# A change to a kernel

A Trainium2 kernel in raw Bass. Each change is traced through the code before it is run; then its result is given, and at the end why.

## The reference

~~~python
import numpy as np
import jax
import jax.numpy as jnp
def _softmax(x, axis=-1):
    return jax.nn.softmax(x, axis=axis)
def _gelu(x):
    return jax.nn.gelu(x, approximate=True)
def _silu(x):
    return jax.nn.silu(x)
def _sigmoid(x):
    return jax.nn.sigmoid(x)
def _layernorm(x, axis=-1, eps=1e-05):
    m = jnp.mean(x, axis=axis, keepdims=True)
    v = jnp.var(x, axis=axis, keepdims=True)
    return (x - m) / jnp.sqrt(v + eps)
def _scatter_add(tgt, idx, src, axis=0):
    return tgt.at[idx].add(src)
def _segment_sum(src, seg, n):
    return jax.ops.segment_sum(src, seg, n)
kernel_name = 'mk_rec_standalone_d1_rec_r8_120f6f'
def setup_inputs(seed: int=0):
    np.random.seed(seed)
    _w = jnp.asarray
    def _rec_inputs():
        import jax
        import jax.numpy as jnp
        _rk = jax.random.key(seed)
        r_x = -0.000611745 + 1.00059 * jax.random.normal(jax.random.fold_in(_rk, 1), (2048, 39, 16), jnp.float32)
        return r_x
    r_x = _rec_inputs()
    def _L0_rec_setup():
        import jax, jax.numpy as jnp
        import numpy as np
        key = jax.random.key(seed)
        k1, k2, k3 = jax.random.split(key, 3)
        B, M, D = (512, 39, 16)
        H = [128, 128]
        x = jax.random.normal(k1, (B, M, D), dtype=jnp.float32)
        W0 = jax.random.normal(k2, (1, M * M, H[0]), dtype=jnp.float32) * 0.05
        W1 = jax.random.normal(k3, (1, M * H[0], H[1]), dtype=jnp.float32) * 0.05
        return {'x': x, 'W0': W0, 'W1': W1}
    _L0_rec_all = _L0_rec_setup()
    _L0_rec_in = {k: v for k, v in _L0_rec_all.items() if k in ('W0', 'W1')}
    del _L0_rec_all
    return {'r_x': r_x, 'L0_rec_W0': _L0_rec_in['W0'], 'L0_rec_W1': _L0_rec_in['W1']}
def reference(r_x, L0_rec_W0, L0_rec_W1):
    import jax
    import jax.numpy as jnp
    def _L0_rec_ref(x, W0, W1):
        import jax, jax.numpy as jnp
        import numpy as np
        m = x.shape[1]
        x0 = x
        xk = x
        outs = []
        for W in (W0, W1):
            Hk = xk.shape[1]
            Hn = W.shape[-1]
            Wr = W.reshape(m, Hk, Hn)
            xk = jnp.einsum('bid,bjd,ijh->bhd', x0, xk, Wr)
            outs.append(xk)
        result = jnp.concatenate(outs, axis=1)
        return jnp.sum(result, axis=-1)
    y = _L0_rec_ref(r_x, L0_rec_W0, L0_rec_W1)
    return y
_drawn_inputs = setup_inputs
def setup_inputs(seed=0):
    import zlib
    import numpy as np
    out = dict(_drawn_inputs(seed))
    spreads = {}
    factors = {}
    for name, (base, spread) in spreads.items():
        noise = np.random.default_rng([zlib.crc32(name.encode()), seed]).standard_normal(out[name].shape)
        drawn = base * np.exp(spread * noise) if base else spread * noise
        out[name] = jnp.asarray(drawn.astype(out[name].dtype))
    for name, factor in factors.items():
        out[name] = (out[name] * factor).astype(out[name].dtype)
    return out
~~~

## The kernel

This version passes the check below.

~~~python
from contextlib import ExitStack
import numpy as np
import concourse.bass as bass
from concourse import mybir
F32 = mybir.dt.float32
F32R = mybir.dt.float32r
ALU = mybir.AluOpType
COPY = mybir.ActivationFunctionType.Copy
SQUARE = mybir.ActivationFunctionType.Square
P = 128
B, M, D = 2048, 39, 16
H = 128
GC = 512
NG = B * D // GC
NT = 6
FULL = NT
TILES = NT + 1
HALF = M // 3
PLACE = {0: 0, 2: 1, 3: 2, 4: 3, 5: 4}
BOTH_RIGHT = 1
NR = len(PLACE)
PARTS = (slice(0, 2), slice(2, 4), slice(4, 5))
PART_OF = {0: 0, BOTH_RIGHT: 0, 2: 0, 3: 1, 4: 1, 5: 2}
STARS = (3, 4, 5)
LEFT = range(18, 30)
PICKED = range(14, 34)
SUB = 32
LO_ROW = 2 * SUB
NQ = GC // P
BQ = P // D
GB = GC // D
MI = M + 1
CB = 8
NB = CB * GC // D
NCH = NG // CB
IB = MI // CB
CP = CB // 2
DVE_PROD = (0, 2, 3, 5)
DVE_LOW = (0, 2, 3)
POOL_PROD = (1, 4)
POOL_LOW = (1, 4, 5)
PSUM_F = {0: 0, 2: 1, 3: 0}
BEFORE_IN_F = {0: (-1, 3), 2: (-1, 2), 3: (0, 0)}
SBUF_F = {5: 0, 1: 1, 4: 2}
ORDER = (*range(NT), FULL, FULL)
HIGH = (0, 1, 2, 4, 3, 5)
HIGH_FIRST = (0, 1, 2, 3, 4, 5)
NU = len(PARTS)
W0_PART = 4
W0_FROM = {0: 1, W0_PART: 2, FULL: 3}
NW = 4
EARLY = 1
PIECES = -(-M // NW)
W1_SLOT = 6
WARM = 9
def rows_of(s, late):
    if s > CB:
        return range(0) if late else range(M - 1, M)
    cut = IB * (s - 1) + (EARLY if s > 1 else 0)
    return range(cut, min(IB * s, M - 1)) if late else range(IB * (s - 1), cut)
def piece(p):
    return slice(NW * p, min(NW * p + NW, M))
def pieces_before(row):
    return min(-(-row // NW), PIECES)
def triples():
    def point(x, i):
        return HALF * (i % 3) + x % HALF
    yield from ((point(x, 0), point(x, 1), point(x, 2)) for x in range(HALF))
    for x in range(HALF):
        for y in range(x + 1, HALF):
            for i in range(3):
                yield point(x, i), point(y, i), point((x + y) * (HALF + 1) // 2, i + 1)
def labels():
    system = list(triples())
    whole = {k * len(system) // P for k in range(P)}
    count = [0] * M
    rows = []
    for triple in (system[k] for k in sorted(whole)):
        apex = min(triple, key=lambda v: (count[v], v))
        count[apex] += 1
        rows.append((apex, *(v for v in triple if v != apex)))
    pairs = [(t[k], t[l]) for n, t in enumerate(system) if n not in whole
             for k, l in ((0, 1), (0, 2), (1, 2))]
    pairs += [(i, i) for i in range(M) if i not in LEFT]
    cap = [len(STARS) * c for c in count]
    held = {v: [] for v in range(M)}
    def settle(pair, tried):
        for v in pair:
            if v in tried:
                continue
            tried.add(v)
            if len(held[v]) < cap[v]:
                held[v].append(pair)
                return True
            for other in held[v]:
                if settle(other, tried):
                    held[v].remove(other)
                    held[v].append(pair)
                    return True
        return False
    for pair in pairs:
        assert settle(pair, set())
    out = []
    for apex, b, c in rows:
        out.append((apex, b, c, *(sum(held[apex].pop()) - apex for _ in STARS)))
    return np.array(out)
def pair_slots(of):
    for m, row in enumerate(of.tolist()):
        for t, k in PLACE.items():
            yield t, m, row[0], row[1 + k]
        yield BOTH_RIGHT, m, row[1 + PLACE[0]], row[1 + PLACE[2]]
def left_rows(u):
    n = len(PICKED)
    for k, i in enumerate(LEFT):
        yield SUB * u + PICKED.index(i), i, "high"
        yield SUB * u + n + k, i, "weight's low"
        yield LO_ROW + SUB * u + PICKED.index(i), i, "low"
def build(nc, xa, xb, xd, xpairs, w0a, w0b, w1, ident, out):
    with ExitStack() as ctx:
        def sb(name, shape, dt=F32):
            return ctx.enter_context(nc.sbuf_tensor(name, shape, dt))
        def ps(name, shape):
            return ctx.enter_context(nc.psum_tensor(name, shape, F32))
        def sem(name):
            return ctx.enter_context(nc.semaphore(name))
        w0h = sb("w0h", [P, NT, H], F32R)
        w0l = sb("w0l", [P, NT, H], F32R)
        w0q = sb("w0q", [P, 2, H], F32R)
        w1h = sb("w1h", [P, M, H], F32R)
        w1l = sb("w1l", [P, M, H], F32R)
        gh = sb("gh", [P, MI * NB], F32R)
        gl = sb("gl", [P, MI * NB], F32R)
        xs = sb("xs", [P, 2, GC])
        xr = sb("xr", [P, 2, NR, GC])
        xp = sb("xp", [P, GC])
        sq = sb("sq", [P, GC], F32R)
        fs = sb("fs", [P, len(SBUF_F), GC])
        fh = sb("fh", [P, NT, GC], F32R)
        fl = sb("fl", [P, NT, GC], F32R)
        x1 = sb("x1", [P, GC])
        x1th = sb("x1th", [P, NQ, H], F32R)
        x1tl = sb("x1tl", [P, NQ, H], F32R)
        xdr = sb("xdr", [P, 2, 2, NQ, MI])
        xdhl = sb("xdhl", [P, 2, 2, NQ, 2, MI], F32R)
        xbd = sb("xbd", [P, 2, BQ, NQ, 2, MI], F32R)
        w1r = sb("w1r", [P, NW, H])
        outs = sb("outs", [P, 2, NB])
        idn = sb("idn", [P, P])
        acc = ps("acc", [P, GC])
        fin = ps("fin", [P, GC])
        pg = ps("pg", [P, 2, GC])
        turn = ps("turn", [P, GC])
        xl = ps("xl", [P, GC])
        fp = ps("fp", [P, 2, GC])
        outs_as_w = outs[:, :, :].rearrange("p a b -> p (a b)").rearrange("p (t h) -> p t h", h=H)
        w0a_raw = [xr[:, 1, NR - 1, :].rearrange("p (t h) -> p t h", h=H),
                   w1r[:, :, :]]
        w0b_raw = [outs_as_w, x1[:, :].rearrange("p (t h) -> p t h", h=H)]
        ident_in = sem("ident_in")
        w0_sum = sem("w0_sum")
        w0_high = sem("w0_high")
        w0_ready = sem("w0_ready")
        xbd_zero = sem("xbd_zero")
        w1_in = sem("w1_in")
        w1_high = sem("w1_high")
        w1_ready = sem("w1_ready")
        w1_ready_dve = sem("w1_ready_dve")
        xs_in = [sem("xs_in0"), sem("xs_in1")]
        xr_in = [[sem(f"xr_in{u}{s}") for s in range(2)] for u in range(NU)]
        xp_in = sem("xp_in")
        xl_ready = sem("xl_ready")
        sq_high = sem("sq_high")
        sq_ready = sem("sq_ready")
        xd_in = [sem("xd_in0"), sem("xd_in1")]
        xd_high = sem("xd_high")
        xd_low = sem("xd_low")
        xbd_in = [sem("xbd_in0"), sem("xbd_in1")]
        prod_dve = sem("prod_dve")
        prod_pool = sem("prod_pool")
        high_done = sem("high_done")
        low_dve = sem("low_dve")
        low_pool = sem("low_pool")
        main_done = sem("main_done")
        x1_ready = sem("x1_ready")
        turned = sem("turned")
        x1t_high = sem("x1t_high")
        x1t_low = sem("x1t_low")
        g_done = sem("g_done")
        g_high = sem("g_high")
        g_low = sem("g_low")
        fin_done = sem("fin_done")
        out1_ready = sem("out1_ready")
        out2_ready = sem("out2_ready")
        outs_dma = sem("outs_dma")
        w0a_in = [sem("w0a_in0"), sem("w0a_in1")]
        w0b_in = [outs_dma, sem("w0b_in1")]
        def halves(p):
            a, b = piece(p).start, piece(p).stop
            cut = (a + b + 1) // 2
            return slice(a, cut), slice(cut, b)
        def w1_raw(p):
            return w1r[:, 0:piece(p).stop - piece(p).start, :]
        def tile_n(g, t):
            return TILES * g + t + 1
        def nth_of(tiles, g, t):
            return len(tiles) * g + tiles.index(t) + 1
        def nth(j, gi):
            return CB // 2 * j + gi // 2 + 1
        def f_at(t):
            return fp[:, PSUM_F[t], :] if t in PSUM_F else fs[:, SBUF_F[t], :]
        def wait_product(eng, g, t):
            if t in POOL_PROD:
                eng.wait_ge(prod_pool, nth_of(POOL_PROD, g, t))
            else:
                eng.wait_ge(prod_dve, nth_of(DVE_PROD, g, t))
        def wait_high(eng, g, t):
            eng.wait_ge(high_done, nth_of(HIGH if g else HIGH_FIRST, g, t))
        def wait_low(eng, g, t):
            if t in POOL_LOW:
                eng.wait_ge(low_pool, nth_of(POOL_LOW, g, t))
            else:
                eng.wait_ge(low_dve, nth_of(DVE_LOW, g, t))
        def g_at(g_buf, odd, gi, q):
            bs = slice(q * BQ, (q + 1) * BQ)
            if odd:
                return g_buf.rearrange("p (m i b) -> p m i b", m=CB, b=GB)[:, gi % CB, :, bs]
            return g_buf.rearrange("p (u m r b) -> p m u r b", u=CB, m=CB, b=GB)[:, gi % CB, :, :, bs]
        def g_row(g_buf, odd, i):
            if odd:
                return g_buf.rearrange("p (m i b) -> p i m b", m=CB, b=GB)[:, i, :, :]
            return g_buf.rearrange("p (u m r b) -> p u r m b", u=CB, m=CB, b=GB)[:, i // IB, i % IB, :, :]
        def x1t_at(g):
            if g == NG - 1:
                return [part[:, 0, :].rearrange("p (q h) -> p q h", h=H) for part in (fh, fl)]
            return x1th, x1tl
        def g_bank(g, q):
            if g == NG - 1:
                return (fp[:, 0, :], fp[:, 1, :], xl[:, :], acc[:, :])[q]
            return pg[:, q % 2, :]
        def g_psum(g, odd, q):
            rows = g_bank(g, q).rearrange("p (b i) -> p b i", b=BQ)[:, :, 0:MI]
            if odd:
                return rows.rearrange("p b i -> p i b")
            return rows.rearrange("p b (u r) -> p u r b", r=IB)
        block = ctx.enter_context(nc.Block())
        @block.sync
        def _(sp):
            def load_x(j, gi):
                sp.dma_start(xs[:, gi % 2, :], xa[CB * j + gi]).then_inc(xs_in[gi % 2], 16)
            def load_right(j, gi, u):
                sp.dma_start(xr[:, gi % 2, PARTS[u], :], xb[CB * j + gi][:, PARTS[u], :])\
                  .then_inc(xr_in[u][gi % 2], 16)
            def load_pair(pn):
                sp.dma_start(xp[:, :], xpairs[pn]).then_inc(xp_in, 16)
            def load_xd(g):
                sp.dma_start(xdr[:, g % 2, :, :, :], xd[g]).then_inc(xd_in[g % 2], 16)
            def w0a_load(k):
                sp.dma_start(w0a_raw[k], w0a[:, W0_PART * k:W0_PART * k + W0_PART, :]).then_inc(w0a_in[k], 16)
            def w0b_load(k):
                sp.dma_start(w0b_raw[k], w0b[:, W0_PART * k:W0_PART * k + W0_PART, :]).then_inc(w0b_in[k], 16)
            def w1_load(p):
                if p:
                    sp.wait_ge(w1_ready, p)
                    sp.wait_ge(w1_ready_dve, p)
                else:
                    sp.wait_ge(w0_ready, 3)
                sp.dma_start(w1_raw(p), w1[:, piece(p), :]).then_inc(w1_in, 16)
            def blocks(g, gi, first):
                if first and gi < 2:
                    sp.wait_ge(xbd_zero, 1)
                else:
                    sp.wait_ge(g_done, NQ * (g - 1))
                if first and gi == 0:
                    sp.wait_ge(main_done, 1)
                s = gi % 2
                for b in range(0, BQ, 2):
                    rows = slice(D * b, D * b + 2 * D)
                    sp.dma_start(xbd[rows, s, b:b + 2, :, :, :].rearrange("p b q s i -> p (b q s i)").bitcast(F32),
                                 xdhl[rows, s, :, :, :, :].rearrange("p b q s i -> p (b q s i)").bitcast(F32))\
                      .then_inc(xbd_in[s], 16)
            def send(c):
                sp.wait_ge(out1_ready, c + 1)
                sp.wait_ge(out2_ready, c + 1)
                sp.dma_start(out[c], outs[:, :, :]).then_inc(outs_dma, 16)
            def send_half(c, k):
                sp.wait_ge((out1_ready, out2_ready)[k], c + 1)
                sp.dma_start(out[c][:, k, :], outs[:, k, :]).then_inc(outs_dma, 16)
            def chunk(j, first, second, last):
                for gi in range(CB):
                    g = CB * j + gi
                    more2 = not (last and gi + 2 >= CB)
                    more3 = not (last and gi + 3 >= CB)
                    if more3:
                        wait_product(sp, g + 1, 4)
                        wait_product(sp, g + 1, 2)
                        load_x(j, gi + 3)
                        load_right(j, gi + 3, 0)
                    blocks(g, gi, first)
                    if gi % 2 == 0 and more2:
                        sp.wait_ge(sq_ready, CP * j + gi // 2 + 1)
                        load_pair(CP * j + gi // 2 + 1)
                    if more3:
                        wait_product(sp, g + 1, 3)
                        load_right(j, gi + 3, 1)
                    if more3:
                        wait_product(sp, g + 1, 5)
                        load_right(j, gi + 3, 2)
                    if not (last and gi + 1 >= CB):
                        sp.wait_ge(xd_low, g + 2)
                    if more3:
                        load_xd(g + 3)
                    if (first or second) and 0 <= g + 1 - W1_SLOT < PIECES:
                        w1_load(g + 1 - W1_SLOT)
                    if gi == 2 and not (first or second):
                        send(j - 2)
            load_x(0, 0)
            load_right(0, 0, 0)
            w0a_load(0)
            w0b_load(0)
            load_right(0, 0, 1)
            load_right(0, 0, 2)
            w0a_load(1)
            w0b_load(1)
            load_pair(0)
            load_x(0, 1)
            load_right(0, 1, 0)
            load_right(0, 1, 1)
            load_xd(0)
            sp.wait_ge(w0_ready, 1)
            load_right(0, 1, 2)
            sp.dma_start(idn[:, :], ident).then_inc(ident_in, 16)
            load_xd(1)
            wait_product(sp, 0, 4)
            wait_product(sp, 0, 2)
            load_x(0, 2)
            load_right(0, 2, 0)
            wait_product(sp, 0, 3)
            load_right(0, 2, 1)
            wait_product(sp, 0, 5)
            load_right(0, 2, 2)
            sp.wait_ge(xd_low, 1)
            load_xd(2)
            chunk(0, True, False, False)
            chunk(1, False, True, False)
            for j in range(2, NCH - 1):
                chunk(j, False, False, False)
            chunk(NCH - 1, False, False, True)
            send(NCH - 2)
            send_half(NCH - 1, 0)
            send_half(NCH - 1, 1)
            sp.wait_ge(outs_dma, 16 * (NCH + 2))
        @block.tensor
        def _(pe):
            def main(j, gi, t, fresh):
                g = CB * j + gi
                if t == 0 and not fresh:
                    pe.wait_ge(x1_ready, g)
                if fresh and t in W0_FROM:
                    pe.wait_ge(w0_ready, W0_FROM[t])
                if t == FULL:
                    if gi % 2 == 0:
                        pe.wait_ge(sq_ready, CP * j + gi // 2 + 1)
                    nc.tensor.matmul(acc[:, :], w0q[:, gi % 2, :], sq[:, :], start=False, stop=True)\
                      .then_inc(main_done, 1)
                    return
                wait_high(pe, g, t)
                wait_low(pe, g, t)
                nc.tensor.matmul(acc[:, :], w0h[:, t, :], fh[:, t, :], start=t == 0, stop=False)
                nc.tensor.matmul(acc[:, :], w0l[:, t, :], fh[:, t, :], start=False, stop=False)
                nc.tensor.matmul(acc[:, :], w0h[:, t, :], fl[:, t, :], start=False, stop=False)\
                  .then_inc(main_done, 1)
            def fill_turn(g, fresh):
                pe.wait_ge(x1_ready, g + 1)
                if fresh:
                    pe.wait_ge(ident_in, 16)
                else:
                    pe.wait_ge(x1t_low, g)
                for q in range(NQ):
                    last = nc.tensor.transpose(turn[:, q * H:(q + 1) * H], x1[:, q * P:(q + 1) * P], idn[:, :])
                last.then_inc(turned, 1)
            def warm_up():
                pe.wait_ge(xbd_zero, 1)
                zeros = xbd[:, 0, :, :, :, :].rearrange("p b q s i -> p (b q s i)")
                for _ in range(WARM):
                    nc.tensor.matmul(acc[:, :], zeros[:, 0:H], zeros[:, 0:GC], start=True, stop=True)
            def g_tile(j, gi, q, fresh):
                g = CB * j + gi
                s = gi % 2
                if q == 0:
                    pe.wait_ge(x1t_low, g + 1)
                    pe.wait_ge(xbd_in[s], 16 * (BQ // 2) * nth(j, gi))
                if g < NG - 1 and not (fresh and q < 2):
                    pe.wait_ge(g_low, NQ * g + q - 1)
                o = g_bank(g, q).rearrange("p (b i) -> p b i", b=BQ)[:, :, 0:MI]
                xh, xlo = xbd[:, s, :, q, 0, :], xbd[:, s, :, q, 1, :]
                th, tl = x1t_at(g)
                nc.tensor.matmul(o, th[:, q, :], xh, start=True, stop=False)
                nc.tensor.matmul(o, th[:, q, :], xlo, start=False, stop=False)
                nc.tensor.matmul(o, tl[:, q, :], xh, start=False, stop=True).then_inc(g_done, 1)
            def final(c, odd, rows, fresh):
                if not rows:
                    return
                if rows[0] == 0:
                    pe.wait_ge(g_low, CB * NQ * (c + 1))
                    if not fresh:
                        pe.wait_ge(out2_ready, c)
                if fresh:
                    pe.wait_ge(w1_ready, pieces_before(rows[-1] + 1))
                    pe.wait_ge(w1_ready_dve, pieces_before(rows[-1] + 1))
                o = fin[:, 0:NB]
                for i in rows:
                    h, lo = g_row(gh, odd, i), g_row(gl, odd, i)
                    nc.tensor.matmul(o, w1h[:, i, :], h, start=i == 0, stop=False)
                    nc.tensor.matmul(o, w1l[:, i, :], h, start=False, stop=False)
                    last = nc.tensor.matmul(o, w1h[:, i, :], lo, start=False, stop=i == M - 1)
                    if i == M - 1:
                        last.then_inc(fin_done, 1)
            def last_rows(j, gi, first, second, odd, late):
                if gi and not first:
                    final(j - 1, not odd, rows_of(gi, late), second)
                if not gi and not (first or second):
                    final(j - 2, odd, rows_of(CB, late), False)
            def last_row(j, gi, first, second, odd):
                if gi == 1 and not (first or second):
                    final(j - 2, odd, rows_of(CB + 1, False), False)
            def chunk(j, first, second, last, odd):
                for gi in range(CB):
                    g = CB * j + gi
                    fresh = first and gi == 0
                    last_row(j, gi, first, second, odd)
                    if not (first and gi < 2):
                        for q in (0, 1):
                            g_tile(j, gi - 2, q, first and gi == 2)
                    last_rows(j, gi, first, second, odd, False)
                    main(j, gi, 0, fresh)
                    main(j, gi, 1, fresh)
                    if not (first and gi < 2):
                        for q in (2, 3):
                            g_tile(j, gi - 2, q, False)
                    main(j, gi, 2, fresh)
                    if not fresh:
                        fill_turn(g - 1, first and gi == 1)
                    main(j, gi, 3, fresh)
                    main(j, gi, 4, fresh)
                    main(j, gi, 5, fresh)
                    last_rows(j, gi, first, second, odd, True)
                    main(j, gi, FULL, fresh)
            warm_up()
            chunk(0, True, False, False, False)
            chunk(1, False, True, False, True)
            for j in range(2, NCH - 1):
                chunk(j, False, False, False, j % 2 == 1)
            chunk(NCH - 1, False, False, True, True)
            for q in (0, 1):
                g_tile(NCH - 1, CB - 2, q, False)
            final(NCH - 2, False, range(IB * (CB - 1), M - 2), False)
            fill_turn(NG - 1, False)
            for q in (2, 3):
                g_tile(NCH - 1, CB - 2, q, False)
            final(NCH - 2, False, range(M - 2, M), False)
            for q in range(NQ):
                g_tile(NCH - 1, CB - 1, q, False)
            final(NCH - 1, True, range(M), False)
        @block.scalar
        def _(act):
            def high(g, t, fresh):
                if not fresh:
                    act.wait_ge(main_done, tile_n(g - 1, t))
                wait_product(act, g, t)
                nc.scalar.activation(fh[:, t, :], f_at(t), COPY).then_inc(high_done, 1)
            def left_out(j, gi, fresh):
                g = CB * j + gi
                act.wait_ge(xs_in[gi % 2], 16 * nth(j, gi))
                if not fresh:
                    act.wait_ge(prod_dve, len(DVE_PROD) * g)
                nc.scalar.activation(xl[:, :], xs[:, gi % 2, :], COPY).then_inc(xl_ready, 1)
            def squares(pn, fresh):
                act.wait_ge(xp_in, 16 * (pn + 1))
                if not fresh:
                    act.wait_ge(main_done, tile_n(2 * pn - 1, FULL))
                nc.scalar.activation(sq[:, :], xp[:, :], SQUARE).then_inc(sq_high, 1)
                act.wait_ge(sq_high, 2 * pn + 1)
                nc.scalar.activation(xp[LO_ROW:P, :], xp[LO_ROW:P, :], SQUARE).then_inc(sq_high, 1)
            def x1_out(g, fresh):
                act.wait_ge(main_done, tile_n(g, FULL))
                if fresh:
                    act.wait_ge(w0_ready, 3)
                else:
                    act.wait_ge(turned, g)
                nc.scalar.activation(x1[:, :], acc[:, :], COPY).then_inc(x1_ready, 1)
            def xd_split(j, gi, fresh):
                g = CB * j + gi
                act.wait_ge(xd_in[gi % 2], 16 * nth(j, gi))
                if not fresh:
                    act.wait_ge(xbd_in[gi % 2], 16 * (BQ // 2) * (nth(j, gi) - 1))
                nc.scalar.activation(xdhl[:, gi % 2, :, :, 0, :], xdr[:, gi % 2, :, :, :], COPY).then_inc(xd_high, 1)
            def turned_high(g):
                act.wait_ge(turned, g + 1)
                nc.scalar.activation(x1t_at(g)[0][:, :, :], turn[:, :].rearrange("p (q h) -> p q h", h=H), COPY)\
                  .then_inc(x1t_high, 1)
            def g_high_part(j, gi, q, odd, held):
                act.wait_ge(g_done, NQ * (CB * j + gi) + q + 1)
                if held is not None:
                    act.wait_ge(out1_ready, held)
                nc.scalar.activation(g_at(gh, odd, gi, q), g_psum(CB * j + gi, odd, q), COPY).then_inc(g_high, 1)
            def final_out(c):
                act.wait_ge(fin_done, c + 1)
                act.wait_ge(outs_dma, 16 * (c + 1))
                nc.scalar.activation(outs[:, 1, :], fin[:, 0:NB], COPY).then_inc(out2_ready, 1)
            def w1_high_part(p):
                act.wait_ge(w1_in, 16 * (p + 1))
                nc.scalar.activation(w1h[:, piece(p), :], w1_raw(p), COPY).then_inc(w1_high, 1)
            def chunk(j, first, second, last, odd):
                for gi in range(CB):
                    g = CB * j + gi
                    prev = not (first and gi == 0)
                    prev2 = not (first and gi < 2)
                    more = not (last and gi == CB - 1)
                    was_odd = odd if gi > 1 else not odd
                    if prev and not (first and gi == 1):
                        x1_out(g - 1, False)
                    if gi == 1 and not (first or second):
                        final_out(j - 2)
                    if prev2:
                        g_high_part(j, gi - 2, 0, was_odd, j - 1 if gi == 1 else None)
                        g_high_part(j, gi - 2, 1, was_odd, None)
                    if more:
                        high(g + 1, 0, False)
                    if first and gi == 0:
                        x1_out(0, True)
                    if gi % 2 == 0 and prev:
                        squares(CP * j + gi // 2, False)
                    if prev2:
                        g_high_part(j, gi - 2, 2, was_odd, None)
                    if more:
                        high(g + 1, 1, False)
                    if prev2:
                        g_high_part(j, gi - 2, 3, was_odd, None)
                    if more:
                        high(g + 1, 2, False)
                    if prev:
                        turned_high(g - 1)
                    if more:
                        xd_split(j, gi + 1, first and gi == 0)
                    if (first or second) and 0 <= g - W1_SLOT < PIECES:
                        w1_high_part(g - W1_SLOT)
                    if more:
                        high(g + 1, 4, False)
                        high(g + 1, 3, False)
                    if more:
                        high(g + 1, 5, False)
                    if not (last and gi + 2 >= CB):
                        left_out(j, gi + 2, False)
            left_out(0, 0, True)
            high(0, 0, True)
            high(0, 1, True)
            act.wait_ge(w0_sum, 1)
            nc.scalar.activation(w0h[:, 0:W0_PART, :], w0a_raw[0], COPY).then_inc(w0_high, 1)
            high(0, 2, True)
            high(0, 3, True)
            high(0, 4, True)
            act.wait_ge(w0_sum, 2)
            nc.scalar.activation(w0h[:, W0_PART:NT, :], w0a_raw[1][:, 0:NT - W0_PART, :], COPY).then_inc(w0_high, 1)
            high(0, 5, True)
            left_out(0, 1, False)
            nc.scalar.activation(x1th[:, 0:2, :], w0a_raw[1][:, NT - W0_PART:W0_PART, :], COPY).then_inc(w0_high, 1)
            nc.scalar.activation(w0q[:, :, :], w0b_raw[1][:, NT - W0_PART:W0_PART, :], COPY).then_inc(w0_high, 1)
            squares(0, True)
            xd_split(0, 0, True)
            chunk(0, True, False, False, False)
            chunk(1, False, True, False, True)
            for j in range(2, NCH - 1):
                chunk(j, False, False, False, j % 2 == 1)
            chunk(NCH - 1, False, False, True, True)
            x1_out(NG - 1, False)
            for q in (0, 1):
                g_high_part(NCH - 1, CB - 2, q, True, None)
            turned_high(NG - 1)
            for q in (2, 3):
                g_high_part(NCH - 1, CB - 2, q, True, None)
            final_out(NCH - 2)
            for q in range(NQ):
                g_high_part(NCH - 1, CB - 1, q, True, NCH - 1 if q == 0 else None)
            final_out(NCH - 1)
        @block.vector
        def _(dve):
            def product(j, gi, t, fresh):
                g = CB * j + gi
                if t == DVE_PROD[0]:
                    dve.wait_ge(xl_ready, g + 1)
                dve.wait_ge(xr_in[PART_OF[t]][gi % 2], 16 * nth(j, gi))
                dg, dt = BEFORE_IN_F.get(t, (-1, t))
                if not (fresh and dg < 0):
                    wait_low(dve, g + dg, dt)
                nc.vector.tensor_tensor(f_at(t), xl[:, :], xr[:, gi % 2, PLACE[t], :], ALU.mult).then_inc(prod_dve, 1)
            def low(g, t):
                wait_high(dve, g, t)
                nc.vector.tensor_tensor(fl[:, t, :], f_at(t), fh[:, t, :], ALU.subtract).then_inc(low_dve, 1)
            def squares_low(pn):
                dve.wait_ge(sq_high, 2 * pn + 2)
                nc.vector.tensor_tensor(sq[LO_ROW:P, :], xp[LO_ROW:P, :], sq[LO_ROW:P, :], ALU.subtract)\
                  .then_inc(sq_ready, 1)
            def turned_low(g):
                dve.wait_ge(x1t_high, g + 1)
                th, tl = x1t_at(g)
                nc.vector.tensor_tensor(tl[:, :, :], turn[:, :].rearrange("p (q h) -> p q h", h=H),
                                        th[:, :, :], ALU.subtract).then_inc(x1t_low, 1)
            def g_low_part(j, gi, q, odd):
                dve.wait_ge(g_high, NQ * (CB * j + gi) + q + 1)
                nc.vector.tensor_tensor(g_at(gl, odd, gi, q), g_psum(CB * j + gi, odd, q), g_at(gh, odd, gi, q),
                                        ALU.subtract).then_inc(g_low, 1)
            def w1_low_part(p):
                dve.wait_ge(w1_high, p + 1)
                rows = halves(p)[1]
                nc.vector.tensor_tensor(w1l[:, rows, :], w1_raw(p)[:, rows.start - piece(p).start:, :], w1h[:, rows, :],
                                        ALU.subtract).then_inc(w1_ready_dve, 1)
            def chunk(j, first, last, odd):
                for gi in range(CB):
                    g = CB * j + gi
                    prev = not (first and gi == 0)
                    prev2 = not (first and gi < 2)
                    more = not (last and gi == CB - 1)
                    was_odd = odd if gi > 1 else not odd
                    if more and g:
                        product(j, gi + 1, 0, False)
                    if prev2:
                        g_low_part(j, gi - 2, 0, was_odd)
                        g_low_part(j, gi - 2, 1, was_odd)
                    if more:
                        product(j, gi + 1, 2, False)
                        low(g + 1, 0)
                        product(j, gi + 1, 3, False)
                    if gi % 2 == 0 and prev:
                        squares_low(CP * j + gi // 2)
                    if prev2:
                        g_low_part(j, gi - 2, 2, was_odd)
                    if more:
                        product(j, gi + 1, 5, False)
                    if prev2:
                        g_low_part(j, gi - 2, 3, was_odd)
                    if more:
                        low(g + 1, 2)
                    if prev:
                        turned_low(g - 1)
                    if 0 <= g - W1_SLOT < PIECES:
                        w1_low_part(g - W1_SLOT)
                    if more:
                        low(g + 1, 3)
            product(0, 0, 0, True)
            dve.wait_ge(w0a_in[0], 16)
            dve.wait_ge(w0b_in[0], 16)
            nc.vector.tensor_tensor(w0a_raw[0], w0a_raw[0], w0b_raw[0], ALU.add).then_inc(w0_sum, 1)
            low(0, 0)
            dve.wait_ge(w0_high, 1)
            nc.vector.tensor_tensor(w0l[:, 0:W0_PART, :], w0a_raw[0], w0h[:, 0:W0_PART, :], ALU.subtract)\
              .then_inc(w0_ready, 1)
            product(0, 0, 2, True)
            product(0, 0, 3, True)
            low(0, 2)
            product(0, 0, 5, True)
            dve.wait_ge(w0a_in[1], 16)
            dve.wait_ge(w0b_in[1], 16)
            two = w0a_raw[1][:, 0:NT - W0_PART, :]
            nc.vector.tensor_tensor(two, two, w0b_raw[1][:, 0:NT - W0_PART, :], ALU.add).then_inc(w0_sum, 1)
            low(0, 3)
            dve.wait_ge(w0_high, 2)
            nc.vector.tensor_tensor(w0l[:, W0_PART:NT, :], two, w0h[:, W0_PART:NT, :], ALU.subtract)\
              .then_inc(w0_ready, 1)
            product(0, 1, 0, False)
            dve.wait_ge(w0_high, 4)
            last_lo = w0b_raw[1][:, NT - W0_PART:W0_PART, :]
            nc.vector.tensor_tensor(last_lo, last_lo, w0q[:, :, :], ALU.subtract).then_inc(w0_sum, 1)
            dve.wait_ge(w0_sum, 3)
            nc.vector.tensor_tensor(w0q[:, :, :], last_lo, x1th[:, 0:2, :], ALU.add).then_inc(w0_ready, 1)
            squares_low(0)
            chunk(0, True, False, False)
            chunk(1, False, False, True)
            for j in range(2, NCH - 1):
                chunk(j, False, False, j % 2 == 1)
            chunk(NCH - 1, False, True, True)
            for q in (0, 1):
                g_low_part(NCH - 1, CB - 2, q, True)
            turned_low(NG - 1)
            for q in (2, 3):
                g_low_part(NCH - 1, CB - 2, q, True)
            for u in range(NQ):
                g_low_part(NCH - 1, CB - 1, u, True)
        @block.gpsimd
        def _(pool):
            def product(j, gi, t, fresh):
                g = CB * j + gi
                if t == BOTH_RIGHT:
                    left, place = xr[:, gi % 2, PLACE[0], :], PLACE[2]
                else:
                    pool.wait_ge(xs_in[gi % 2], 16 * nth(j, gi))
                    left, place = xs[:, gi % 2, :], PLACE[t]
                pool.wait_ge(xr_in[PART_OF[t]][gi % 2], 16 * nth(j, gi))
                if not fresh:
                    wait_low(pool, g - 1, t)
                nc.gpsimd.tensor_tensor(f_at(t), xr[:, gi % 2, place, :], left, ALU.mult).then_inc(prod_pool, 1)
            def low(g, t):
                wait_high(pool, g, t)
                nc.gpsimd.tensor_tensor(fl[:, t, :], f_at(t), fh[:, t, :], ALU.subtract).then_inc(low_pool, 1)
            def xd_split(g, gi):
                pool.wait_ge(xd_high, g + 1)
                nc.gpsimd.tensor_tensor(xdhl[:, gi % 2, :, :, 1, :], xdr[:, gi % 2, :, :, :],
                                        xdhl[:, gi % 2, :, :, 0, :], ALU.subtract).then_inc(xd_low, 1)
            def w1_low_part(p):
                pool.wait_ge(w1_high, p + 1)
                rows = halves(p)[0]
                nc.gpsimd.tensor_tensor(w1l[:, rows, :], w1_raw(p)[:, 0:rows.stop - rows.start, :], w1h[:, rows, :],
                                        ALU.subtract).then_inc(w1_ready, 1)
            def first_out(c, odd):
                pool.wait_ge(g_low, CB * NQ * (c + 1))
                pool.wait_ge(outs_dma, 16 * (c + 1))
                nc.gpsimd.tensor_tensor(outs[:, 0, :].rearrange("p (m b) -> p m b", m=CB), g_row(gh, odd, M),
                                        g_row(gl, odd, M), ALU.add).then_inc(out1_ready, 1)
            def chunk(j, first, second, last, odd):
                for gi in range(CB):
                    g = CB * j + gi
                    more = not (last and gi == CB - 1)
                    if more and g:
                        product(j, gi + 1, 1, False)
                    if more:
                        product(j, gi + 1, 4, False)
                    if g:
                        low(g, 5)
                    if more:
                        low(g + 1, 1)
                        xd_split(g + 1, gi + 1)
                    if (first or second) and 0 <= g - W1_SLOT < PIECES:
                        w1_low_part(g - W1_SLOT)
                    if more:
                        low(g + 1, 4)
                    if gi == 5 and not first:
                        first_out(j - 1, not odd)
            nc.gpsimd.memset(xbd[:, :, :, :, :, :].rearrange("p u b q s i -> p (u b q s i)").bitcast(F32), 0.0)\
              .then_inc(xbd_zero, 1)
            product(0, 0, 1, True)
            low(0, 1)
            product(0, 0, 4, True)
            low(0, 4)
            product(0, 1, 1, False)
            low(0, 5)
            xd_split(0, 0)
            chunk(0, True, False, False, False)
            chunk(1, False, True, False, True)
            for j in range(2, NCH - 1):
                chunk(j, False, False, False, j % 2 == 1)
            chunk(NCH - 1, False, False, True, True)
            first_out(NCH - 1, True)
def kernel(r_x, L0_rec_W0, L0_rec_W1):
    import concourse.bacc as bacc
    from concourse.bass_utils import run_bass_kernel_spmd
    x = np.asarray(r_x)
    w0 = np.asarray(L0_rec_W0).reshape(M, M, H)
    w1 = np.asarray(L0_rec_W1).reshape(M, H, H)
    xt = x.transpose(1, 0, 2).reshape(M, NG, GC)
    of = labels()
    xa = np.ascontiguousarray(xt[of[:, 0]].transpose(1, 0, 2))
    rows = [*PICKED, *LEFT]
    xpairs = np.ascontiguousarray(np.tile(xt[rows].reshape(SUB, NG // 2, 2, GC).transpose(1, 2, 0, 3)
                                          .reshape(NG // 2, 2 * SUB, GC), (1, 2, 1)))
    xo = np.ones((B * D, MI), x.dtype)
    xo[:, 0:M] = x.transpose(0, 2, 1).reshape(B * D, M)
    xd = np.zeros((NG, P // (2 * D), 2, D, 2, NQ, MI), x.dtype)
    for v in range(2):
        xd[:, :, v, :, v] = xo.reshape(NG, NQ, P // (2 * D), 2, D, MI)[:, :, :, v].transpose(0, 2, 3, 1, 4)
    xd = xd.reshape(NG, P, 2, NQ, MI)
    w0a = np.zeros((P, len(ORDER), H), w0.dtype)
    w0b = np.zeros((P, len(ORDER), H), w0.dtype)
    for t, m, i, j in pair_slots(of):
        w0a[m, ORDER.index(t)] = w0[i, j]
        if i != j:
            w0b[m, ORDER.index(t)] = w0[j, i]
    for u in range(2):
        for m, i, what in left_rows(u):
            (w0b if what == "weight's low" else w0a)[m, ORDER.index(FULL) + u] = w0[i, i]
    xb = np.ascontiguousarray(xt[of[:, 1:].T].transpose(2, 1, 0, 3))
    arrays = {
        "xa": xa, "xb": xb, "xd": xd, "xpairs": xpairs,
        "w0a": w0a, "w0b": w0b, "w1": np.ascontiguousarray(w1.transpose(1, 0, 2)),
        "ident": np.eye(P, dtype=np.float32),
    }
    nc = bacc.Bacc("TRN2", target_bir_lowering=False, num_devices=1, dynamic_dma_scratch_size=1024)
    args = [nc.dram_tensor(f"{n}_dram", a.shape, F32, kind="ExternalInput").ap() for n, a in arrays.items()]
    out = nc.dram_tensor("out_dram", (NCH, P, 2, NB), F32, kind="ExternalOutput").ap()
    build(nc, *args, out)
    r = run_bass_kernel_spmd(nc, [{f"{n}_dram": a for n, a in arrays.items()}], core_ids=[0])
    got = r.results[0]["out_dram"]
    return np.ascontiguousarray(got.transpose(0, 3, 2, 1)).reshape(B, 2 * H)
~~~

## The check

Each version is built for the chip and then run in the instruction-level simulator with its race detector on. The run must end, and the outputs must be finite and agree with the reference within bounds. A version can fail by a data race, a semaphore race, a deadlock, NaN or inf, wrong values, a read of memory that it has not written, or a refusal by the build. The simulator fills memory that was never written with NaN and refuses most reads of bytes that still belong to an earlier tile.

## Change 1, to the kernel above

~~~diff
--- before.py
+++ after.py
@@ -630,8 +630,6 @@
                         product(j, gi + 1, 2, False)
                         low(g + 1, 0)
                         product(j, gi + 1, 3, False)
-                    if gi % 2 == 0 and prev:
-                        squares_low(CP * j + gi // 2)
                     if prev2:
                         g_low_part(j, gi - 2, 2, was_odd)
                     if more:
@@ -705,6 +703,10 @@
                 pool.wait_ge(xd_high, g + 1)
                 nc.gpsimd.tensor_tensor(xdhl[:, gi % 2, :, :, 1, :], xdr[:, gi % 2, :, :, :],
                                         xdhl[:, gi % 2, :, :, 0, :], ALU.subtract).then_inc(xd_low, 1)
+            def squares_low(pn):
+                pool.wait_ge(sq_high, 2 * pn + 2)
+                nc.gpsimd.tensor_tensor(sq[LO_ROW:P, :], xp[LO_ROW:P, :], sq[LO_ROW:P, :], ALU.subtract)\
+                  .then_inc(sq_ready, 1)
             def w1_low_part(p):
                 pool.wait_ge(w1_high, p + 1)
                 rows = halves(p)[0]
@@ -725,6 +727,10 @@
                         product(j, gi + 1, 4, False)
                     if g:
                         low(g, 5)
+                    if gi % 2 == 0 and g:
+                        wait_low(pool, g, 5)
+                        squares_low(CP * j + gi // 2)
+                        pool.wait_ge(sq_ready, CP * j + gi // 2 + 1)
                     if more:
                         low(g + 1, 1)
                         xd_split(g + 1, gi + 1)
~~~

### Trace

1. Hunk one removes from the Vector chunk `if gi % 2 == 0 and prev: squares_low(...)`, which touched `sq`, `xp`, `sq_high` and `sq_ready`. Hunk two defines `squares_low` on GpSimd, same operands and semaphores. Hunk three calls it in the GpSimd chunk after `low(g, 5)`, with an added `wait_low(pool, g, 5)` before and `pool.wait_ge(sq_ready, CP * j + gi // 2 + 1)` after. The Vector prologue call `squares_low(0)` stays.

2. Is every pair split exactly once? NG = 64, NCH = 8, CP = 4. Vector does pn=0. GpSimd skips g=0 because `g` is falsy, then does g=2 (pn=1), g=4 (pn=2), up to g=62 (pn=4·7+3=31). The old guard `prev` was false only at g=0, so the set of pn values is unchanged and `sq_ready` ends at 32.

3. Are the operands legal on GpSimd? `sq` and `xp` are SBUF, partitions 64..127. The Trainium skill's PSUM page bars GpSimd from PSUM; none is touched. F32 and F32R inputs with an F32R output also occur in `low` for `fs`, `fh`, `fl`. The operation is elementwise in place, so each core stays on its own partitions, and both inputs start in one quadrant.

4. Can `sq_ready` now be met by the wrong increment, with two engines raising it? The pn=1 increment follows `pool.wait_ge(sq_high, 4)`. ScalarE reaches 4 in `squares(1)` after `main_done` ≥ tile_n(1, FULL)=14, and TensorE's FULL at g=0 waited `sq_ready` ≥ 1 before that. The SP wait at g=0 also precedes `load_pair(1)`, which `squares(1)` needs through `xp_in` ≥ 32. Vector's increment thus comes before both waits and both precede GpSimd's first. Later increments come from one engine, each behind its own `sq_ready` wait.

5. Do the bytes race? GpSimd reads `xp` and `sq` after `sq_high` ≥ 2pn+2, when both ScalarE squares are complete. The reload of `xp` waits `sq_ready` ≥ pn+1, hence GpSimd's completion. ScalarE's next write of `sq` waits `main_done` of (2pn+1, FULL), later on TensorE's queue than FULL at 2pn, which waited `sq_ready`. All closed.

6. Is the added `wait_low(pool, g, 5)` reachable? It asks `low_pool` ≥ 3g+3. The prologue gives 3; iteration 0 adds low(1,1) and low(1,4) to reach 5; iteration 1's low(1,5) gives 6. At g=2 the count is 9 after low(2,5), and 9 is asked. At g=62 both are 189. The trailing `sq_ready` wait is met by the instruction just issued.

7. Does blocking GpSimd mid-iteration close a cycle? At g=2 it awaits ScalarE's `squares(1)`. Before that ScalarE does x1_out(1), g_high_part of g=0 for q=0,1, and high(3,0). These need FULL at g=1, whose low(1,5) is behind GpSimd; g_tile(0), whose `xbd_in` comes from SP's iteration 0; and main(2,0), with `low_dve`. product(3,0) is Vector's. Nothing there needs GpSimd's later low(3,1), xd_split(3) or low(3,4).

8. Middle trip g=10: TensorE's early final of c=0 has row 5 and needs two W1 pieces; GpSimd finishes pieces 0..3 by iteration 9. SP's wait for `xd_low` from the previous iteration is met by xd_split(10), done in iteration 9. `load_pair(5)` was issued in SP's iteration 8 after `sq_ready` ≥ 5, from g=8. At g=62, `load_pair(31)` was issued at g=60, where `more2` holds. No cycle. `first_out` falls on gi=5, an odd trip.

9. Did the Vector queue lose an order? The removed wait was `sq_high`. Next come g_low_part (waits `g_high`), product(g+1,5) (waits `low_pool` of (g,5), which follows ScalarE's high(g,5)), low (waits `high_done`, itself behind `main_done`), and turned_low (waits `x1t_high`). Each carries its own reason.

10. Did TensorE or SP use `sq_ready` as evidence about Vector? TensorE's reuse of `pg` waits `g_low`, of `turn` waits `x1t_low`, of `fin` waits `out2_ready`. In `chunk`, SP's reloads of `xs`, `xr`, `xdr` and `xbd` wait on products, `xd_low` or `g_done`. These name the readers directly.

11. The riskiest access is GpSimd's in-place write of `sq[LO_ROW:P, :]` against TensorE's reads and ScalarE's next square; TensorE's FULL wait on `sq_ready` and ScalarE's `main_done` wait close it. Arithmetic is the same fp32 subtraction. No fault was found, so a pass is forecast.

Verdict before the run: it passes the check (chance of passing: 93 in 100).

### Result

The version passed the check. It also gave the right result on a Trainium2 chip.

## Why change 1 passed

A near version failed with a data race:

~~~text
RaceCondition: Serialization hazard (Pool instruction with Q7 core 4 reading SBUF partitions 64-79 then Pool instruction with Q7 core 0 reading SBUF partitions 64-79): the earlier instruction is Pool instruction #26 and engine Pool is only synchronized with Pool instructions through #23 when the current instruction issues; two Q7 cores both reading, or both writing, the same 16 SBUF partitions at the same time can corrupt data and hang the Pool engine (seen on trn2 hardware). Make the Pool engine wait for the earlier instruction's completion before it issues the current one.
Earlier instruction:
[cut]
~~~

From that version to this one:

~~~diff
--- before.py
+++ after.py
@@ -729,5 +729,7 @@
                         low(g, 5)
                     if gi % 2 == 0 and g:
+                        wait_low(pool, g, 5)
                         squares_low(CP * j + gi // 2)
+                        pool.wait_ge(sq_ready, CP * j + gi // 2 + 1)
                     if more:
                         low(g + 1, 1)
~~~

The moved instruction works on `sq[LO_ROW:P, :]`, partitions 64 to 127. Q7 cores are counted from the operand's start partition (a settled fact, and how the message labels the cores), so core 0 serves partitions 64-79 in `squares_low`. The other GpSimd instructions span all 128 partitions, and there core 4 serves 64-79. The Trainium skill's GPSIMD page says consecutive Pool instructions are not a barrier between cores.

Two lines order them. `wait_low(pool, g, 5)` asks `low_pool` ≥ 3g+3, which only completion of the preceding `low(g, 5)` gives (9 at g=2). `pool.wait_ge(sq_ready, CP * j + gi // 2 + 1)` holds the next full-width instruction, `low(g+1, 1)`, until the split completes.

The near version differs only by lacking these two waits. Its message reports core 4, then core 0, reading partitions 64-79. That is the order of entry into `squares_low`, so the first wait prevents it; the pair is likely `low(g, 5)` and `squares_low`, the listing being cut. The mirror hazard on exit, which the second wait prevents, was not run by itself. The deciding rule comes from the message: two cores may not both read, or both write, the same 16 partitions at once.

The trace in hindsight. The forecast was right, but the reasons miss the deciding risk. Step 3 is false: "each core stays on its own partitions". In `squares_low` core 0 serves 64-79, while in a 128-partition instruction core 4 does. Step 6 counted the added `low_pool` wait correctly (6 after iteration 1's `low(1, 5)`, 9 asked at g=2, 189 at g=62) and saw that the `sq_ready` wait is met, but tested only whether they can be met, not what they order. Step 11's "riskiest access" is therefore wrong: it is the handover between Pool instructions on partitions 64-127. The pair, `sq_ready` and W1 piece counts in steps 2, 4 and 8 recount correctly. The result settles the deadlock doubt of step 7 and the semaphore doubt of step 4.

To carry over. When an instruction on a partition range starting above 0 moves onto GpSimd among full-width ones, map each Q7 core from the start partition. Then check for a completion wait before it and after it.
